# A change to a kernel

A Trainium2 kernel in Tile for eight cores. Each change is traced through the code before it is run; then its result is given, and at the end why.

## The inputs

From the reference program:

~~~python
kernel_name = 'mk_vit_tower_d1_tok_img4096_r4_60071d'
~~~

The reference program's inputs, by name, type and shape, before any split over the cores:

~~~text
x: bfloat16 [16, 128, 64, 2]
L0_tok_log_dt: bfloat16 [128]
L0_tok_B: bfloat16 [128, 64, 2]
L0_tok_inv_A_real: bfloat16 [128, 64]
L0_tok_A_imag: bfloat16 [128, 64]
L0_attn_wq: bfloat16 [4096, 1024]
L0_attn_wk: bfloat16 [1024, 1024]
L0_attn_wv: bfloat16 [1024, 1024]
L0_attn_wo: bfloat16 [1024, 4096]
L0_ffn_W: bfloat16 [1024, 1024]
L0_ffn_bias: bfloat16 [1024]
L0_ffn_A: bfloat16 [16, 16, 1024]
L0_ffn_Bf: bfloat16 [16, 1024, 16]
L0_ffn_coeffs: bfloat16 [16]
L0_ffn_scales: bfloat16 [16]
~~~

## The kernel

This version passes the check below. Lines that stand in the diff are not repeated here, as marked.

~~~python
import math
from contextlib import ExitStack
import numpy as np
# ... lines 4 to 15 stand in the diff
        "L0_tok_log_dt": (R8,),
        "L0_tok_B": (R8, None, None),
        "L0_tok_inv_A_real": (R8, None),
        "L0_tok_A_imag": (R8, None),
        "L0_attn_wq": (R8, None),
        "L0_attn_wk": (R8, None),
        "L0_attn_wv": (R8, None),
        "L0_attn_wo": (R8, None),
        "L0_ffn_W": (R8, None),
        "L0_ffn_Bf": (None, R8, None),
    }
# ... lines 27 to 323 stand in the diff
        nc.sync.dma_start(out=Bf_n[:], in_=ins["L0_ffn_Bf"][:, :, :].rearrange("e o r -> o e r"))
        wer = lp.tile([128, 4], BF, name="wer")
        for t in range(2):
            for i, nm in enumerate(("L0_ffn_coeffs", "L0_ffn_scales")):
                nc.sync.dma_start(
                    out=wer[:, 2 * i + t : 2 * i + t + 1],
# ... lines 330 to 341 stand in the diff
        V.tensor_copy(xc[:, :, 0], xT[:, :, 0].rearrange("p r a h -> p a r h"))
        S.activation(xc[:, :, 1], xT[:, :, 1].rearrange("p r a h -> p a r h"), ACT.Copy)
        V.tensor_tensor(xsq[:], xcf, xcf, op=ALU.mult)
        cosr = cp.tile([128, 2, 128], F32, name="cosr")
        sinr = cp.tile([128, 2, 128], BF, name="sinr")
        cos2 = cosr[:].rearrange("p c s -> p (c s)").unsqueeze(1).to_broadcast([128, 2, 256])
        sin2 = sinr[:].rearrange("p c s -> p (c s)").unsqueeze(1).to_broadcast([128, 2, 256])
        def two(ap):
            return ap.rearrange("p (k t) -> p k t", k=2)
        def project(w, g0, direct=False):
            p = pmm.tile([128, 512], F32, name="mm")
            for i in range(2):
                for a in range(8):
                    T.matmul(
                        p[:, i * 256 : (i + 1) * 256],
                        lhsT=w[:, g0 + i, a, :],
                        rhs=xT[:, :, :, a, :].rearrange("p r c h -> p c r h") if direct else xcf[:, a, :],
                        start=a == 0,
                        stop=a == 7,
                    )
            return p
        def rope(dst, p):
            rope2(dst, p, rope1(p))
        def rope1(p):
            qs = lw.tile([128, 512], BF, name="qs")
            S.activation(qs[0:64, :], p[64:128, :], ACT.Copy)
            S.activation(qs[64:128, :], p[0:64, :], ACT.Copy)
            return qs
        def rope2(dst, p, qs):
            m1 = lw.tile([128, 512], BF, name="m1")
            V.tensor_tensor(two(m1[:]), two(p[:]), cos2, op=ALU.mult)
            V.tensor_tensor(two(qs[:]), two(qs[:]), sin2, op=ALU.mult)
            G.tensor_tensor(dst, qs[:], m1[:], op=ALU.add)
        Kt = cp.tile([128, 8, 256], BF, name="Kt")
# ... lines 376 to 381 stand in the diff
                T.matmul(pst[:, i * 256 : (i + 1) * 256], lhsT=ones, rhs=src[:, a, :], start=a == 0, stop=a == 7)
        rstd = cp.tile([128, 256], F32, name="rstd")
        mean = cp.tile([128, 256], F32, name="mean")
# ... lines 385 to 399 stand in the diff
        prt = psc.tile([128, 512], F32, name="sc")
        for c in range(2):
# ... lines 402 to 408 stand in the diff
        V.tensor_copy(rT[:], prt[:, 0:2])
        for i in range(4):
            rope(kdst(2 * i), pk[i])
# ... lines 412 to 417 stand in the diff
                        p[:],
                        lhsT=xcf[:, a, c * 128 : (c + 1) * 128],
                        rhs=wv_all[:, q * 4 : q * 4 + 4, a, :],
                        start=a == 0,
                        stop=a == 7,
                    )
                S.activation(Vt[:, c, q * 512 : (q + 1) * 512], p[:], ACT.Copy, scale=rT[:, c : c + 1])
        attnT = lp.tile([128, 8, 4, 256], BF, name="attnT")
        scl = 1.0 / math.sqrt(128.0)
        units = [(j, g) for j in range(4) for g in (0, 2, 4, 6)]
        N = len(units)
        pq, Qs, PR, SU, PT, PO = {}, {}, {}, {}, {}, {}
        def proj(u):
            j, g = units[u]
            pq[u] = project(wq_all[j], g)
        def rope_a(u):
            pq[u] = pq[u], rope1(pq[u])
        def rope_b(u):
            Qs[u] = l3.tile([128, 512], BF, name="Q")
            rope2(Qs[u][:], *pq.pop(u))
        def ropeq(u):
            Qs[u] = l3.tile([128, 512], BF, name="Q")
            rope(Qs[u][:], pq.pop(u))
        def blk(i, c):
            return slice(i * 256 + c * 128, i * 256 + c * 128 + 128)
        IC = [(i, c) for i in range(2) for c in range(2)]
        def scores(u):
            j, g = units[u]
            ps = psc.tile([128, 512], F32, name="sc")
            Q = Qs.pop(u)
            for i, c in IC:
                T.matmul(
                    ps[:, blk(i, c)],
                    lhsT=Q[:, blk(i, c)],
                    rhs=Kt[:, g + i, c * 128 : (c + 1) * 128],
                    start=True,
                    stop=True,
                )
            return ps
        def softmax(u, ps):
            s = lw.tile([128, 512], F32, name="s")
            mx = l3.tile([128, 4], F32, name="mx")
            pr = l3.tile([128, 512], BF, name="pr")
            su = l3.tile([128, 4], F32, name="su")
            for n, (i, c) in enumerate(IC):
# ... lines 463 to 469 stand in the diff
                    op1=ALU.min,
                    accum_out=mx[:, n : n + 1],
                )
            for n, (i, c) in enumerate(IC):
                S.activation(
                    pr[:, blk(i, c)], s[:, blk(i, c)], ACT.Exp, scale=-1.0, bias=mx[:, n : n + 1],
                    accum_out=su[:, n : n + 1],
                )
            PR[u], SU[u] = pr, su
        def normalise(u):
            su = SU.pop(u)
            V.reciprocal(su[:], su[:])
            b = PR[u][:].rearrange("p (n k) -> p n k", n=4)
            G.tensor_tensor(b, b, su[:].unsqueeze(2).to_broadcast([128, 4, 128]), op=ALU.mult)
        def transpose(u):
            pT = ptr.tile([128, 1024], BF, name="tr")
            pr = PR.pop(u)
            for i, c in IC:
                T.transpose(pT[:, blk(i, c)], pr[:, blk(i, c)], ident)
            PT[u] = lw.tile([128, 512], BF, name="prT")
            V.tensor_copy(PT[u][:], pT[:, 0:512])
        def pv(u):
            j, g = units[u]
            po = psc.tile([128, 512], F32, name="sc")
            pT = PT.pop(u)
            for i, c in IC:
                T.matmul(
                    po[:, blk(i, c)],
                    lhsT=Vt[:, c, (g + i) * 128 : (g + i + 1) * 128],
                    rhs=pT[:, blk(i, c)],
                    start=True,
                    stop=True,
                )
            PO[u] = po
        def out_copy(u):
            j, g = units[u]
            if u % 2:
                V.tensor_copy(attnT[:, g : g + 2, j, :], two(PO.pop(u)[:]))
            else:
                S.activation(attnT[:, g : g + 2, j, :], two(PO.pop(u)[:]), ACT.Copy)
        cc3 = {}
        def open2():
            for j in (2, 3):
                wo_all.append(cp.tile([128, 8, 8, 128], BF, name=f"wo_all{j}", tag=("wv_all", "wk_all")[j - 2]))
            cc3["ww"] = cp.tile([128, 8, 8, 128], BF, name="ww_all", tag="wq_all0")
            cc3["cm"] = tc.collective(
                replica_groups=GROUPS, shared_outs=[wo_all[2][:], wo_all[3][:], cc3["ww"][:]], sems=3
# ... lines 517 to 523 stand in the diff
            V.tensor_tensor(wern[:], wer[:, 0:2], wer[:, 2:4], op=ALU.mult)
            for t in range(2):
                p = ptr.tile([128, 1024], BF, name="tr")
                T.transpose(p[:, 0:128], Bf_n[:, 8 * t : 8 * t + 8, :].rearrange("o e r -> o (e r)"), ident)
                V.tensor_scalar(BwT[:, t, :], p[:, 0:128], wern[:, t : t + 1], None, op0=ALU.mult)
        def ww_piece():
            s_ww = np_.tile([128, 1024], BF, name="snd")
            for q in range(2):
                p = psc.tile([128, 512], F32, name="sc")
                for i in range(4):
                    a = q * 4 + i
                    o = p[:, i * 128 : (i + 1) * 128]
                    T.matmul(o, lhsT=nat["ww"][:, a * 128 : (a + 1) * 128], rhs=ident, start=True, stop=False)
                    for t in range(2):
                        T.matmul(o, lhsT=A_n[:, t, a * 128 : (a + 1) * 128], rhs=BwT[:, t, :], start=False, stop=t == 1)
                V.tensor_copy(s_ww[:, q * 512 : (q + 1) * 512], p[:])
            ag(cc3["cc"], 2, cc3["ww"], s_ww)
            cc3["cm"].__exit__(None, None, None)
        pw = {}
        CH = [(jj, g) for jj in range(4) for g in range(8)]
        def wo_mm(c, q, n):
            if n == 0:
                pw[c, q] = pmm.tile([128, 512], F32, name="mm")
            jj, g = CH[n]
            T.matmul(
                pw[c, q][:],
                lhsT=attnT[:, g, jj, c * 128 : (c + 1) * 128],
                rhs=wo_all[g // 2][:, q * 4 : q * 4 + 4, (g % 2) * 4 + jj, :],
                start=n == 0,
                stop=False,
            )
        def residual(c, q):
            for i in range(4):
                a = q * 4 + i
                T.matmul(
                    pw[c, q][:, i * 128 : (i + 1) * 128],
                    lhsT=xcf[:, a, c * 128 : (c + 1) * 128],
                    rhs=ident,
                    start=False,
                    stop=i == 3,
                )
        early_wo = [(0, q, n) for q in range(2) for n in range(24)]
        def fill(k):
            for _ in range(min(k, len(early_wo))):
                wo_mm(*early_wo.pop(0))
        proj(0)
        proj(1)
        ropeq(0)
        proj(2)
        ropeq(1)
        for u in range(N + 3):
            if u < N:
                ps = scores(u)
            if 0 <= u - 3 < N and u % 2:
                out_copy(u - 3)
            if 0 <= u - 1 < N:
                normalise(u - 1)
            if u + 2 < N:
                rope_a(u + 2)
            if u < N:
                softmax(u, ps)
            if 0 <= u - 2 < N:
                transpose(u - 2)
            if 0 <= u - 3 < N and u % 2 == 0:
                out_copy(u - 3)
            if u + 2 < N:
                rope_b(u + 2)
            if u + 3 < N:
# ... lines 592 to 597 stand in the diff
            elif u == 4:
                wo_piece(3)
            elif u == 5:
                lora()
            elif u == 6:
                ww_piece()
            if 0 <= u - 2 < N:
                pv(u - 2)
        ww_all = cc3["ww"]
        fill(99)
        for q in range(2):
            for n in range(24, 32):
                wo_mm(0, q, n)
            residual(0, q)
        tail = cp.tile([128, 8192], BF, name="tail", tag="wq_all3")
        x2a = lp.tile([128, 2, 1024], BF, name="x2a", tag="A_n")
        og = [cp.tile([128, 8, 1024], BF, name=f"og{c}", tag=f"wq_all{c + 1}") for c in range(2)]
        st, mv, rs, h2b = {}, {}, {}, {}
        def stats(c, q):
            if q == 0:
                st[c] = wp.tile([128, 2, 6], F32, name="st")
            V.bn_stats(st[c][:, q, :], pw[c, q][:])
        def norm2(c):
# ... lines 621 to 627 stand in the diff
                    x2a[:, c, q * 512 : (q + 1) * 512], pw[c, q][:], mv[:, 0:1], rs[:],
                    op0=ALU.subtract, op1=ALU.mult,
                )
            h2b[c] = tail[:, c * 2048 : (c + 1) * 2048].bitcast(F32)
            for q in range(2):
                qs = slice(q * 512, q * 512 + 512)
                V.tensor_tensor(h2b[c][:, qs], pw[c, q][:], bias_b[:, qs], op=ALU.add)
        def x2t(c):
            p = ptr.tile([128, 1024], BF, name="tr")
            for a in range(8):
                T.transpose(p[:, a * 128 : (a + 1) * 128], x2a[:, c, a * 128 : (a + 1) * 128], ident)
            for q in range(2):
                b = 4096 + c * 1024 + q * 512
                S.activation(tail[:, b : b + 512], p[:, q * 512 : (q + 1) * 512], ACT.Copy)
        def ffn(c, q):
            x2T = tail[:, 4096 + c * 1024 : 5120 + c * 1024].rearrange("p (a t) -> p a t", a=8)
            os_ = tail[:, 6144 + c * 1024 + q * 512 : 6656 + c * 1024 + q * 512]
            p = psc.tile([128, 512], F32, name="sc")
            for a in range(8):
                T.matmul(
                    p[:], lhsT=x2T[:, a, :], rhs=ww_all[:, q * 4 : q * 4 + 4, a, :], start=a == 0, stop=a == 7
                )
            V.tensor_tensor(os_, p[:], h2b[c][:, q * 512 : (q + 1) * 512], op=ALU.add)
            return os_
        engs = [nc.sync, nc.scalar]
        with tc.collective(replica_groups=GROUPS, shared_outs=[o[:] for o in og], sems=4) as cc2:
            def send(c, q, os_):
                k = c * 2 + q
                qs = slice(q * 512, q * 512 + 512)
                inc = cc2.remote_dma_broadcast_einops(
                    og[c][:, :, qs], os_, remote_sem=cc2.sems[k], repeat="R p f -> S p R f"
                )
                cc2.wait_inc(cc2.sems[k], inc, acquire=[og[c][:, :, qs]])
                engs[k % 2].dma_start(
                    out=out[:, :, qs].rearrange("(r c) t d -> c t r d", c=2)[c], in_=og[c][:, :, qs]
                )
            stats(0, 0)
            stats(0, 1)
            for n in range(32):
                wo_mm(1, 0, n)
            residual(1, 0)
            norm2(0)
            stats(1, 0)
            x2t(0)
            for n in range(32):
                wo_mm(1, 1, n)
            residual(1, 1)
            stats(1, 1)
            o = ffn(0, 0)
            norm2(1)
            send(0, 0, o)
            o = ffn(0, 1)
            send(0, 1, o)
            x2t(1)
            for q in range(2):
                o = ffn(1, q)
                send(1, q, o)
        ctx.close()
        late.__exit__(None, None, None)
~~~

## The check

Each version is built for the chip and then run in the instruction-level simulator with its race detector on. The run must end, and the outputs must be finite and agree with the reference within bounds. A version can fail by a data race, a semaphore race, a deadlock, NaN or inf, wrong values, a read of memory that it has not written, or a refusal by the build. The simulator fills memory that was never written with NaN and refuses most reads of bytes that still belong to an earlier tile. Tile gives a tile its slot at its first write; tiles of one tag take their slots in the order in which the code first writes them, while other ready work may be reordered; a deadlock over slots is found when the kernel is built.

## Change 1, to the kernel above

~~~diff
--- before.py
+++ after.py
@@ -4,12 +4,16 @@
 from concourse import mybir
 F32 = mybir.dt.float32
 BF = mybir.dt.bfloat16
+I32 = mybir.dt.int32
 ACT = mybir.ActivationFunctionType
 ALU = mybir.AluOpType
 AX = mybir.AxisListType
+ET = mybir.EngineType
 R8 = ("core_a", "core_b", "hbm")
 GROUPS = [list(range(8))]
 MAGIC = 12582912.0
+TURN = 4294967296.0
+NK = 18
 def input_shard_spec():
     return {
         "x": (None, R8, None, None),
@@ -27,297 +31,305 @@
 def _consts():
     import ml_dtypes
     p = np.arange(128)
-    half = (p >= 64).astype(np.float64)
+    im = p >= 64
     inv = 1.0 / 10000.0 ** (np.arange(0, 128, 2, dtype=np.float64) / 128)
     ang = np.arange(128)[None, :] * inv[p % 64][:, None]
-    cos = np.cos(ang)
-    sin = np.sin(ang) * np.where(p < 64, -1.0, 1.0)[:, None]
-    mask = np.where(np.arange(128)[None, :] <= p[:, None], 0.0, -1e30)
-    f = np.zeros((128, 128 + 128 + 128 + 128 + 16 + 8), np.float32)
-    f[:, 0:128] = np.arange(128)[None, :]
-    f[:, 128:256] = cos
-    f[:, 256:384] = sin
-    f[:, 384:512] = mask
-    f[:, 512:520] = 128.0 * np.arange(8)[None, :]
-    f[:, 520:528] = 128.0 * np.arange(8)[None, :]
-    k = 528
-    f[:, k + 0] = np.where(half, 0.5, 0.25)
-    f[:, k + 1] = np.where(half, 0.0, 0.25)
-    f[:, k + 2] = np.where(half, 0.75, 0.0)
-    f[:, k + 3] = np.where(half, 0.0, -1.0)
-    f[:, k + 4] = np.where(half, 1.0, 0.0)
-    f[:, k + 5] = 1e-5
-    f[:, k + 6] = 0.25
-    f[:, k + 7] = 1.0
+    f = np.zeros((128, 384), np.float32)
+    f[:, 0:128] = np.cos(ang)
+    f[:, 128:256] = np.sin(ang) * np.where(p < 64, -1.0, 1.0)[:, None]
+    f[:, 256:384] = np.where(np.arange(128)[None, :] <= p[:, None], 0.0, -1e30)
     b = np.zeros((128, 256), np.float32)
     b[:, 0:128] = np.eye(128)
     b[:, 128:256] = 1.0 / 1024
-    return f, b.astype(ml_dtypes.bfloat16)
+    def q(t):
+        return np.int64(t * TURN).astype(np.uint32).view(np.int32)
+    k = np.concatenate([128 * np.arange(8), 128 * np.arange(8), [1, 1]])
+    c = np.zeros((128, 256), np.int32)
+    c[:, 0:7] = 2 ** np.arange(7)
+    c[:, 7:25] = k
+    c[:, 25:33] = q(0.25)
+    c[:64, 41] = q(0.25)
+    c[64:, 42] = q(0.75)
+    c[:, 43] = np.where(im, q(0.5), q(0.25))
+    g = c.view(np.float32)
+    g[:, 44:62] = k
+    g[:, 62] = np.where(im, 0.0, -1.0)
+    g[:, 63] = np.where(im, 1.0, 0.0)
+    g[:, 64] = 1e-5
+    g[:, 65] = 1.0
+    g[:, 128:256] = np.arange(128)
+    return f, b.astype(ml_dtypes.bfloat16), c
 def kernel(tc, ins, outs):
     nc = tc.nc
     ctx = ExitStack()
     V, S, G, T = nc.vector, nc.scalar, nc.gpsimd, nc.tensor
     out = outs[0]
-    cf_np, cb_np = _consts()
+    cf_np, cb_np, ci_np = _consts()
     cf_d = nc.inline_tensor(cf_np, name="cst_f")
     cb_d = nc.inline_tensor(cb_np, name="cst_b")
+    ci_d = nc.inline_tensor(ci_np, name="cst_i")
     with tc.sbuf_pool(name="const", bufs=1) as cp, tc.sbuf_pool(
         name="work", bufs=2
     ) as wp, tc.sbuf_pool(name="nat", bufs=3) as np_, tc.psum_pool(name="mm", bufs=4) as pmm, tc.psum_pool(
         name="sc", bufs=2
     ) as psc, tc.psum_pool(name="tr", bufs=2) as ptr:
-        cf = cp.tile([128, 536], F32, name="cf")
+        cf = cp.tile([128, 384], F32, name="cf")
         cb = cp.tile([128, 256], BF, name="cb")
+        ci = cp.tile([128, 256], I32, name="ci")
+        cif = ci[:].bitcast(F32)
         ident = cb[:, 0:128]
         ones = cb[:, 128:256]
-        iota = cf[:, 0:128]
-        K = 528
+        iota = cif[:, 128:256]
+        eps = cif[:, 64:65]
+        cmask = cf[:, 256:384]
         wv_all = cp.tile([128, 8, 8, 128], BF, name="wv_all")
         wk_all = cp.tile([128, 8, 8, 128], BF, name="wk_all")
         wq_all = [cp.tile([128, 8, 8, 128], BF, name=f"wq_all{j}") for j in range(4)]
         wo_all = [cp.tile([128, 8, 8, 128], BF, name=f"wo_all{j}") for j in range(2)]
         xT = cp.tile([128, 8, 2, 8, 16], BF, name="xT")
         shared = [wv_all, wk_all, *wq_all, *wo_all, xT]
-        prm_b = cp.tile([16, 320], BF, name="prm_b")
-        ld_b = cp.tile([128, 16], BF, name="ld_b")
-        xn = cp.tile([128, 2, 128], BF, name="xn")
-        nc.sync.dma_start(out=cf[:], in_=cf_d[:, :])
-        nc.scalar.dma_start(out=cb[:], in_=cb_d[:, :])
-        nc.scalar.dma_start(out=ld_b[:], in_=ins["L0_tok_log_dt"][:].partition_broadcast(128))
-        nc.sync.dma_start(out=prm_b[:, 0:64], in_=ins["L0_tok_inv_A_real"][:, :])
-        nc.sync.dma_start(out=prm_b[:, 64:128], in_=ins["L0_tok_A_imag"][:, :])
-        nc.sync.dma_start(out=prm_b[:, 128:256], in_=ins["L0_tok_B"][:, :, :].rearrange("h n r -> h (n r)"))
-        nc.scalar.dma_start(
-            out=xn[:],
-            in_=ins["x"][:, :, :, :].rearrange("(t c) h n r -> (c h) t (n r)", t=2)
-            if False
-            else ins["x"][:, :, :, :].rearrange("c h n r -> (c h) (n r)").rearrange("(t p) f -> p t f", p=128),
-        )
+        bias_b = cp.tile([128, 1024], BF, name="bias_b")
+        early = tc.sbuf_pool(name="early", bufs=1)
+        ep = early.__enter__()
+        ctx.enter_context(tc.manual_schedule(engines={ET.PE, ET.Activation, ET.DVE, ET.Pool}))
+        ld_b = ep.tile([128, 16], BF, name="ld_b")
+        prm_b = ep.tile([16, 4, 2, 64], BF, name="prm_b")
+        xn = ep.tile([128, 2, 2, 128], BF, name="xn")
         nat = {}
         def load_nat(name, ap):
             t = np_.tile([128, 1024], BF, name="nat")
             nc.sync.dma_start(out=t[:], in_=ap)
             nat[name] = t
-        bias_b = cp.tile([128, 1024], BF, name="bias_b")
-        early = tc.sbuf_pool(name="early", bufs=1)
-        ep = early.__enter__()
-        dt = cp.tile([128, 16], F32, name="dt")
-        S.activation(dt[:], ld_b[:], ACT.Exp)
+        S.dma_start(out=cb[:], in_=cb_d[:, :])
+        S.dma_start(out=ld_b[:], in_=ins["L0_tok_log_dt"][:].partition_broadcast(128))
+        for i, nm in enumerate(("L0_tok_inv_A_real", "L0_tok_A_imag")):
+            nc.sync.dma_start(out=prm_b[:, i], in_=ins[nm][:, :].unsqueeze(1).to_broadcast([16, 2, 64]))
+        nc.sync.dma_start(
+            out=prm_b[:, 2:4].rearrange("h a b n -> h (a b n)").rearrange("h (a f) -> h a f", a=2),
+            in_=ins["L0_tok_B"][:, :, :].rearrange("h n r -> h (n r)").unsqueeze(1).to_broadcast([16, 2, 128]),
+        )
+        S.dma_start(out=ci[:], in_=ci_d[:, :])
+        load_nat("wk", ins["L0_attn_wk"][:, :])
+        xrow = ins["x"][:, :, :, :].rearrange("c h n r -> (c h) (n r)").rearrange("(t p) f -> p t f", p=128)
+        for t in range(2):
+            nc.sync.dma_start(out=xn[:, t], in_=xrow[:, t].unsqueeze(1).to_broadcast([128, 2, 128]))
+        load_nat("wv", ins["L0_attn_wv"][:, :])
+        load_nat("wq0", ins["L0_attn_wq"][0:128, :])
+        nc.sync.dma_start(out=cf[:], in_=cf_d[:, :])
+        snds = {}
+        def centre_sum(name):
+            dst = snds[name] = np_.tile([128, 1024], BF, name="snd")
+            nm = snds[name + "m"] = wp.tile([128, 1], F32, name="nmean")
+            S.activation(dst[:], nat[name][:], ACT.Copy, scale=-1.0 / 1024, accum_out=nm[:])
+        def centre(name):
+            w = nat[name]
+            V.tensor_scalar(w[:], w[:], snds[name + "m"][:], None, op0=ALU.add)
+        def flip(name):
+            p = snds[name + "p"] = ptr.tile([128, 1024], BF, name="tr")
+            for a in range(8):
+                T.transpose(p[:, a * 128 : (a + 1) * 128], nat[name][:, a * 128 : (a + 1) * 128], ident)
+        def evict(name, eng):
+            if name not in snds:
+                snds[name] = np_.tile([128, 1024], BF, name="snd")
+            p = snds.pop(name + "p")
+            if eng is V:
+                V.tensor_copy(snds[name][:], p[:])
+            else:
+                S.activation(snds[name][:], p[:], ACT.Copy)
+        def ag(cc, k, dst, src):
+            inc = cc.remote_dma_broadcast_einops(
+                dst[:].rearrange("p r a o -> p r (a o)"), src[:], remote_sem=cc.sems[k], repeat="R p f -> S p R f"
+            )
+            cc.wait_inc(cc.sems[k], inc, acquire=[dst[:]])
+        cm1 = tc.collective(replica_groups=GROUPS, shared_outs=[t[:] for t in shared], sems=9)
+        cc1 = cm1.__enter__()
+        sem_of = {"wk": 0, "wv": 2, "wq0": 3, "wq1": 4, "wq2": 5, "wq3": 6, "wo0": 7, "wo1": 8}
+        dst_of = {"wk": wk_all, "wv": wv_all, "wo0": wo_all[0], "wo1": wo_all[1]}
+        dst_of.update({f"wq{j}": wq_all[j] for j in range(4)})
+        def send1(name):
+            ag(cc1, sem_of[name], dst_of[name], snds.pop(name))
+        sm = ep.tile([128, 24, 16], F32, name="sm")
+        def s_(i, n=1):
+            return sm[:, i] if n == 1 else sm[:, i : i + n]
+        dt = s_(0)
+        S.activation(dt, ld_b[:], ACT.Exp)
         pt = psc.tile([128, 512], F32, name="sc")
-        prm = ep.tile([128, 4, 16], F32, name="prm")
-        srcs = [
-            prm_b[:, 0:64],
-            prm_b[:, 64:128],
-            prm_b[:, 128:256].rearrange("h (n r) -> h n r", r=2)[:, :, 0],
-            prm_b[:, 128:256].rearrange("h (n r) -> h n r", r=2)[:, :, 1],
-        ]
-        dup = ep.tile([16, 4, 2, 64], BF, name="dup")
-        for i, s in enumerate(srcs):
-            V.tensor_copy(dup[:, i, :, :], s.unsqueeze(1).to_broadcast([16, 2, 64]))
         for i in range(4):
             T.matmul(
                 pt[:, i * 16 : (i + 1) * 16],
-                lhsT=dup[:, i, :, :].rearrange("h a n -> h (a n)"),
+                lhsT=prm_b[:, i].rearrange("h a n -> h (a n)")
+                if i < 2
+                else prm_b[:, 2:4].rearrange("h a b n -> h (a b n)").rearrange("h (m r) -> h m r", r=2)[:, :, i - 2],
                 rhs=ident[0:16, 0:16],
                 start=True,
                 stop=True,
             )
-        V.tensor_copy(prm[:].rearrange("p a h -> p (a h)"), pt[:, 0:64])
-        ai, Br, Bi = prm[:, 1, :], prm[:, 2, :], prm[:, 3, :]
-        sm = ep.tile([128, 24, 16], F32, name="sm")
-        def s_(i):
-            return sm[:, i, :]
-        ar, dar, f0, E, t0, t1, rden = (s_(i) for i in range(7))
-        S.activation(ar, prm[:, 0, :], ACT.Exp)
-        V.tensor_scalar(ar, ar, -1.0, None, op0=ALU.mult)
-        V.tensor_tensor(dar, ar, dt[:], op=ALU.mult)
-        V.tensor_tensor(t0, ai, dt[:], op=ALU.mult)
-        V.tensor_scalar(t0, t0, 1.0 / (2 * math.pi), None, op0=ALU.mult)
-        V.tensor_scalar(t1, t0, MAGIC, MAGIC, op0=ALU.add, op1=ALU.subtract)
-        V.tensor_tensor(f0, t0, t1, op=ALU.subtract)
-        ph = ep.tile([128, 16, 128], F32, name="ph")
-        pu = ep.tile([128, 16, 128], F32, name="pu")
-        V.tensor_tensor(
-            ph[:],
-            f0.unsqueeze(2).to_broadcast([128, 16, 128]),
-            iota.unsqueeze(1).to_broadcast([128, 16, 128]),
-            op=ALU.mult,
-        )
-        V.tensor_scalar(pu[:], ph[:], cf[:, K : K + 1], MAGIC, op0=ALU.add, op1=ALU.add)
-        V.scalar_tensor_tensor(
-            ph[:].rearrange("p h b -> p (h b)"),
-            in0=pu[:].rearrange("p h b -> p (h b)"),
-            scalar=MAGIC,
-            in1=ph[:].rearrange("p h b -> p (h b)"),
-            op0=ALU.subtract,
-            op1=ALU.subtract,
-        )
-        pa = ep.tile([128, 16, 18], F32, name="pa")
-        pau = ep.tile([128, 16, 18], F32, name="pau")
-        V.tensor_tensor(
-            pa[:, :, 0:16],
-            f0.unsqueeze(2).to_broadcast([128, 16, 16]),
-            cf[:, 512:528].unsqueeze(1).to_broadcast([128, 16, 16]),
-            op=ALU.mult,
-        )
-        V.tensor_scalar(pa[:, :, 0:8], pa[:, :, 0:8], 0.25, None, op0=ALU.add)
-        V.tensor_scalar(pa[:, :, 16], f0, cf[:, K + 1 : K + 2], None, op0=ALU.add)
-        V.tensor_scalar(pa[:, :, 17], f0, cf[:, K + 2 : K + 3], None, op0=ALU.add)
-        V.tensor_scalar(pau[:], pa[:], MAGIC, MAGIC, op0=ALU.add, op1=ALU.subtract)
-        V.tensor_tensor(pa[:], pa[:], pau[:], op=ALU.subtract)
+        ar, prm, t0, t1 = s_(1), s_(2, 3), s_(5), s_(6)
+        ai, Br, Bi = s_(2), s_(3), s_(4)
+        Fi = ep.tile([128, 16], I32, name="Fi")
+        S.activation(ar, pt[:, 0:16], ACT.Exp)
+        V.tensor_copy(prm.rearrange("p a h -> p (a h)"), pt[:, 16:64])
+        centre_sum("wk")
+        V.scalar_tensor_tensor(t0, in0=ai, scalar=TURN / (2 * math.pi), in1=dt, op0=ALU.mult, op1=ALU.mult)
+        V.tensor_scalar(t1, t0, MAGIC * TURN, MAGIC * TURN, op0=ALU.add, op1=ALU.subtract)
+        V.tensor_tensor(Fi[:], t0, t1, op=ALU.subtract)
+        dar = s_(7)
+        V.scalar_tensor_tensor(dar, in0=ar, scalar=-1.0, in1=dt, op0=ALU.mult, op1=ALU.mult)
+        FK = ep.tile([128, 7, 16], I32, name="FK")
+        pa = ep.tile([128, NK, 16], I32, name="pa")
+        G.tensor_tensor(
+            FK[:], Fi[:].unsqueeze(1).to_broadcast([128, 7, 16]),
+            ci[:, 0:7].unsqueeze(2).to_broadcast([128, 7, 16]), op=ALU.mult,
+        )
+        ph = ep.tile([128, 128, 16], I32, name="ph")
+        V.tensor_copy(ph[:, 0], ci[:, 43:44].to_broadcast([128, 16]))
+        for e in range(7):
+            k = 1 << e
+            V.tensor_tensor(
+                ph[:, k : 2 * k], ph[:, 0:k], FK[:, e].unsqueeze(1).to_broadcast([128, k, 16]), op=ALU.add
+            )
         mb = ep.tile([128, 16, 128], BF, name="mb")
-        for h in range(16):
+        dm = ep.tile([128, 8, 128], F32, name="dm")
+        pm = ep.tile([128, NK, 16], F32, name="pm")
+        G.tensor_tensor(
+            pm[:], dar.unsqueeze(1).to_broadcast([128, NK, 16]),
+            cif[:, 44:62].unsqueeze(2).to_broadcast([128, NK, 16]), op=ALU.mult,
+        )
+        G.tensor_tensor(
+            dm[:], dar[:, 8:16].unsqueeze(2).to_broadcast([128, 8, 128]),
+            iota.unsqueeze(1).to_broadcast([128, 8, 128]), op=ALU.mult,
+        )
+        G.tensor_tensor(
+            pa[:], Fi[:].unsqueeze(1).to_broadcast([128, NK, 16]),
+            ci[:, 7:25].unsqueeze(2).to_broadcast([128, NK, 16]), op=ALU.mult,
+        )
+        G.tensor_tensor(pa[:], pa[:], ci[:, 25:43].unsqueeze(2).to_broadcast([128, NK, 16]), op=ALU.add)
+        for h in range(8):
             S.activation(mb[:, h, :], iota, ACT.Exp, scale=dar[:, h : h + 1])
-        ma = ep.tile([128, 16, 8], F32, name="ma")
-        V.tensor_tensor(
-            ma[:],
-            dar.unsqueeze(2).to_broadcast([128, 16, 8]),
-            cf[:, 512:520].unsqueeze(1).to_broadcast([128, 16, 8]),
-            op=ALU.mult,
-        )
-        S.activation(ma[:], ma[:], ACT.Exp)
-        S.activation(E, dar, ACT.Exp)
-        vb = ep.tile([128, 16, 128], BF, name="vb")
-        ph2pi = s_(20)[:, 0:1]
-        V.tensor_scalar(ph2pi, cf[:, K : K + 1], 2 * math.pi, None, op0=ALU.mult)
-        S.activation(pa[:], pa[:], ACT.Sin, scale=2 * math.pi)
-        S.activation(vb[:], ph[:], ACT.Sin, scale=-2 * math.pi, bias=ph2pi)
-        V.tensor_tensor(vb[:], vb[:], mb[:], op=ALU.mult)
-        X1, X2, U1, U2, G1, G2 = (s_(i) for i in range(7, 13))
-        V.tensor_tensor(X1, E, pa[:, :, 16], op=ALU.mult)
-        V.tensor_scalar(X1, X1, cf[:, K + 3 : K + 4], None, op0=ALU.add)
-        V.tensor_tensor(X2, E, pa[:, :, 17], op=ALU.mult)
-        V.tensor_scalar(X2, X2, cf[:, K + 4 : K + 5], None, op0=ALU.add)
-        V.tensor_tensor(t0, ar, ar, op=ALU.mult)
-        V.tensor_tensor(t1, ai, ai, op=ALU.mult)
-        V.tensor_tensor(t0, t0, t1, op=ALU.add)
-        V.reciprocal(rden, t0)
-        V.tensor_scalar(rden, rden, 2.0, None, op0=ALU.mult)
-        def lin(o, a, p, b, q, op):
-            V.tensor_tensor(t0, a, p, op=ALU.mult)
-            V.tensor_tensor(t1, b, q, op=ALU.mult)
-            V.tensor_tensor(o, t0, t1, op=op)
-        lin(U1, X1, ar, X2, ai, ALU.add)
-        lin(U2, X1, ai, X2, ar, ALU.subtract)
-        V.tensor_tensor(U1, U1, rden, op=ALU.mult)
-        V.tensor_tensor(U2, U2, rden, op=ALU.mult)
-        lin(G1, Br, U1, Bi, U2, ALU.add)
-        lin(G2, Br, U2, Bi, U1, ALU.subtract)
-        W1 = cp.tile([128, 16, 8], BF, name="W1")
-        W2 = cp.tile([128, 16, 8], BF, name="W2")
-        wa = ep.tile([128, 4, 16, 8], F32, name="wa")
-        ca, sa = pa[:, :, 0:8], pa[:, :, 8:16]
-        g1b = G1.unsqueeze(2).to_broadcast([128, 16, 8])
-        g2b = G2.unsqueeze(2).to_broadcast([128, 16, 8])
-        V.tensor_tensor(wa[:, 0], g1b, ca, op=ALU.mult)
-        V.tensor_tensor(wa[:, 1], g2b, sa, op=ALU.mult)
-        V.tensor_tensor(wa[:, 2], g2b, ca, op=ALU.mult)
-        V.tensor_tensor(wa[:, 3], g1b, sa, op=ALU.mult)
-        V.tensor_tensor(wa[:, 0], wa[:, 0], wa[:, 1], op=ALU.add)
-        V.tensor_tensor(wa[:, 2], wa[:, 2], wa[:, 3], op=ALU.subtract)
-        V.tensor_tensor(W1[:], wa[:, 0], ma[:], op=ALU.mult)
-        V.tensor_tensor(W2[:], wa[:, 2], ma[:], op=ALU.mult)
+        S.activation(pm[:], pm[:], ACT.Exp)
+        S.activation(mb[:, 8:16], dm[:], ACT.Exp)
+        al, be, u0, u1 = s_(8), s_(9), s_(10), s_(11)
+        G.tensor_tensor(u0, ar, ar, op=ALU.mult)
+        G.tensor_tensor(u1, ai, ai, op=ALU.mult)
+        G.tensor_tensor(u0, u0, u1, op=ALU.add)
+        centre("wk")
+        flip("wk")
+        V.reciprocal(s_(12), u0)
+        V.tensor_scalar(s_(12), s_(12), 2.0, None, op0=ALU.mult)
+        evict("wk", V)
         xri = ep.tile([128, 2, 16, 16], BF, name="xri")
-        xd = ep.tile([128, 2, 2, 2, 64], BF, name="xd")
-        for t in range(2):
-            for r in range(2):
-                V.tensor_copy(
-                    xd[:, t, r, :, :],
-                    xn[:, t, :].rearrange("p (n r) -> p n r", r=2)[:, :, r].unsqueeze(1).to_broadcast([128, 2, 64]),
-                )
         px = psc.tile([128, 512], F32, name="sc")
         for t in range(2):
             for r in range(2):
                 T.matmul(
                     px[:, (r * 2 + t) * 128 : (r * 2 + t + 1) * 128],
-                    lhsT=xd[:, t, r, :, :].rearrange("p a n -> p (a n)"),
+                    lhsT=xn[:, t].rearrange("p a f -> p (a f)").rearrange("p (m r) -> p m r", r=2)[:, :, r],
                     rhs=ident,
                     start=True,
                     stop=True,
                 )
-        S.activation(
-            xri[:].rearrange("p r h c -> p r c h"),
-            px[:].rearrange("p (r c h) -> p r c h", r=2, c=16),
-            ACT.Copy,
-        )
-        P12 = ep.tile([128, 2, 16, 8, 16], BF, name="P12", tag="pu")
-        P1, P2 = P12[:, 0], P12[:, 1]
-        for P, r, W in ((P1, 0, W1), (P2, 1, W2)):
-            for a in range(2):
-                hs = slice(a * 8, a * 8 + 8)
-                V.tensor_tensor(
-                    P[:, hs],
-                    xri[:, r, hs].unsqueeze(2).to_broadcast([128, 8, 8, 16]),
-                    W[:, hs].unsqueeze(3).to_broadcast([128, 8, 8, 16]),
-                    op=ALU.mult,
-                )
-        for a in range(2):
-            hs = slice(a * 8, a * 8 + 8)
-            V.tensor_tensor(P1[:, hs], P1[:, hs], P2[:, hs], op=ALU.add)
+        V.tensor_copy(
+            xri[:].rearrange("p r h c -> p r c h"), px[:].rearrange("p (r c h) -> p r c h", r=2, c=16)
+        )
+        ap_, ip_ = s_(13), s_(14)
+        G.tensor_tensor(ap_, ar, s_(12), op=ALU.mult)
+        G.tensor_tensor(ip_, ai, s_(12), op=ALU.mult)
+        G.tensor_tensor(u0, Br, ap_, op=ALU.mult)
+        G.tensor_tensor(u1, Bi, ip_, op=ALU.mult)
+        G.tensor_tensor(al, u1, u0, op=ALU.subtract)
+        G.tensor_tensor(u0, Br, ip_, op=ALU.mult)
+        G.tensor_tensor(u1, Bi, ap_, op=ALU.mult)
+        G.tensor_tensor(be, u0, u1, op=ALU.add)
+        G.tensor_copy(s_(10), al)
+        send1("wk")
+        SC = 2 * math.pi / TURN * (1 - 2.0**-22)
+        zs = ep.tile([128, NK, 16], F32, name="zs")
+        vb = ep.tile([128, 16, 128], BF, name="vb")
+        S.activation(zs[:], pa[:], ACT.Sin, scale=SC)
+        for k in range(2):
+            hs = slice(k * 8, k * 8 + 8)
+            S.activation(vb[:, hs], ph[:, :, hs].rearrange("p b h -> p h b"), ACT.Sin, scale=SC)
+        V.tensor_tensor(zs[:], zs[:], pm[:], op=ALU.mult)
+        X = zs[:, 16:18]
+        V.tensor_tensor(X, X, cif[:, 62:64].unsqueeze(2).to_broadcast([128, 2, 16]), op=ALU.add)
+        xa, xb, G1, G2 = s_(16, 2), s_(18, 2), s_(20), s_(21)
+        V.tensor_tensor(xa, X, s_(8, 2), op=ALU.mult)
+        V.tensor_tensor(xb, X, s_(9, 2), op=ALU.mult)
+        V.tensor_tensor(G1, s_(16), s_(17), op=ALU.add)
+        V.tensor_tensor(G2, s_(18), s_(19), op=ALU.subtract)
+        zc, zn = zs[:, 0:8], zs[:, 8:16]
+        g1b = G1.unsqueeze(1).to_broadcast([128, 8, 16])
+        g2b = G2.unsqueeze(1).to_broadcast([128, 8, 16])
+        wa = ep.tile([128, 4, 8, 16], F32, name="wa")
+        Wd = ep.tile([128, 2, 16, 8, 2], BF, name="Wd")
+        def dup(i):
+            return wa[:, i].unsqueeze(3).to_broadcast([128, 8, 16, 2])
+        P = ep.tile([128, 2, 16, 8, 16], BF, name="P")
+        def product(r, k):
+            hs = slice(k * 8, k * 8 + 8)
+            V.tensor_tensor(
+                P[:, r, hs].rearrange("p h a c -> p (h a c)"),
+                xri[:, r, hs].unsqueeze(2).to_broadcast([128, 8, 8, 16]),
+                Wd[:, r, hs].rearrange("p h a t -> p (h a) t").unsqueeze(2).to_broadcast([128, 64, 8, 2]),
+                op=ALU.mult,
+            )
+        V.tensor_tensor(wa[:, 0], g1b, zc, op=ALU.mult)
+        V.tensor_tensor(wa[:, 1], g2b, zn, op=ALU.mult)
+        V.tensor_tensor(wa[:, 2], g2b, zc, op=ALU.mult)
+        V.tensor_tensor(wa[:, 3], g1b, zn, op=ALU.mult)
+        V.tensor_tensor(Wd[:, 0].rearrange("p h a t -> p a h t"), dup(0), dup(1), op=ALU.add)
+        V.tensor_tensor(Wd[:, 1].rearrange("p h a t -> p a h t"), dup(2), dup(3), op=ALU.subtract)
+        G.tensor_tensor(vb[:, 8:16], vb[:, 8:16], mb[:, 8:16], op=ALU.mult)
+        product(0, 0)
+        V.tensor_tensor(vb[:, 0:8], vb[:, 0:8], mb[:, 0:8], op=ALU.mult)
+        product(1, 0)
         xs = ep.tile([128, 16, 8, 16], BF, name="xs")
-        for q in range(4):
+        def kernel_mm(q):
             pk = pmm.tile([128, 512], F32, name="mm")
             for i in range(4):
                 h = q * 4 + i
-                T.matmul(
-                    pk[:, i * 128 : (i + 1) * 128],
-                    lhsT=vb[:, h, :],
-                    rhs=P1[:, h].rearrange("p a c -> p (a c)"),
-                    start=True,
-                    stop=True,
-                )
+                for r in range(2):
+                    T.matmul(
+                        pk[:, i * 128 : (i + 1) * 128],
+                        lhsT=vb[:, h, :],
+                        rhs=P[:, r, h].rearrange("p a c -> p (a c)"),
+                        start=r == 0,
+                        stop=r == 1,
+                    )
+            return pk
+        def kernel_out(q, pk, eng):
             o = xs[:, :, :, q * 4 : q * 4 + 4]
             i_ = pk[:].rearrange("p (h a c) -> p c a h", h=4, a=8)
-            if q % 2:
+            if eng is V:
                 V.tensor_copy(o, i_)
             else:
                 S.activation(o, i_, ACT.Copy)
-        def prep(name, centre, alt):
-            w = nat[name]
-            dst = np_.tile([128, 1024], BF, name="snd")
-            if centre:
-                nm = wp.tile([128, 1], F32, name="nmean")
-                V.tensor_reduce(nm[:], w[:], axis=AX.X, op=ALU.add)
-                V.tensor_scalar(nm[:], nm[:], -1.0 / 1024, None, op0=ALU.mult)
-                V.tensor_scalar(w[:], w[:], nm[:], None, op0=ALU.add)
-            p = ptr.tile([128, 1024], BF, name="tr")
-            for a in range(8):
-                T.transpose(p[:, a * 128 : (a + 1) * 128], w[:, a * 128 : (a + 1) * 128], ident)
-            if alt:
-                V.tensor_copy(dst[:], p[:])
-            else:
-                S.activation(dst[:], p[:], ACT.Copy)
-            return dst
-        def ag(cc, k, dst, src):
-            inc = cc.remote_dma_broadcast_einops(
-                dst[:].rearrange("p r a o -> p r (a o)"), src[:], remote_sem=cc.sems[k], repeat="R p f -> S p R f"
-            )
-            cc.wait_inc(cc.sems[k], inc, acquire=[dst[:]])
-        with tc.collective(replica_groups=GROUPS, shared_outs=[t[:] for t in shared], sems=9) as cc:
-            load_nat("wk", ins["L0_attn_wk"][:, :])
-            load_nat("wv", ins["L0_attn_wv"][:, :])
-            ag(cc, 0, wk_all, prep("wk", True, 1))
-            inc = cc.remote_dma_broadcast_einops(
-                xT[:].rearrange("p r c a h -> p r (c a h)"),
-                xs[:].rearrange("p (s c) a h -> p s (c a h)", s=8),
-                remote_sem=cc.sems[1],
-                rearrange="R p s f -> s p R f",
-            )
-            cc.wait_inc(cc.sems[1], inc, acquire=[xT[:]])
-            ag(cc, 2, wv_all, prep("wv", True, 0))
-            for j in range(4):
-                load_nat(f"wq{j}", ins["L0_attn_wq"][j * 128 : (j + 1) * 128, :])
-                ag(cc, 3 + j, wq_all[j], prep(f"wq{j}", True, j % 2))
-            for j in range(2):
-                load_nat(f"wo{j}", ins["L0_attn_wo"][:, j * 1024 : (j + 1) * 1024])
-                ag(cc, 7 + j, wo_all[j], prep(f"wo{j}", False, j % 2))
+        pk0, pk1 = kernel_mm(0), kernel_mm(1)
+        kernel_out(0, pk0, S)
+        kernel_out(1, pk1, S)
+        product(0, 1)
+        product(1, 1)
+        pk2, pk3 = kernel_mm(2), kernel_mm(3)
+        kernel_out(2, pk2, S)
+        kernel_out(3, pk3, V)
+        inc = cc1.remote_dma_broadcast_einops(
+            xT[:].rearrange("p r c a h -> p r (c a h)"),
+            xs[:].rearrange("p (s c) a h -> p s (c a h)", s=8),
+            remote_sem=cc1.sems[1],
+            rearrange="R p s f -> s p R f",
+        )
+        cc1.wait_inc(cc1.sems[1], inc, acquire=[xT[:]])
+        for i, nm in enumerate(("wv", "wq0")):
+            centre_sum(nm)
+            centre(nm)
+            flip(nm)
+            evict(nm, V if i else S)
+            send1(nm)
         early.__exit__(None, None, None)
         late = tc.sbuf_pool(name="late", bufs=1)
         lp = late.__enter__()
         lw = ctx.enter_context(tc.sbuf_pool(name="latew", bufs=2))
         l3 = ctx.enter_context(tc.sbuf_pool(name="late3", bufs=3))
-        ET = mybir.EngineType
-        ctx.enter_context(tc.manual_schedule(engines={ET.PE, ET.Activation, ET.DVE, ET.Pool}))
         A_n = lp.tile([128, 2, 1024], BF, name="A_n")
         nc.sync.dma_start(out=A_n[:], in_=ins["L0_ffn_A"][:, :, :].rearrange("(t e) r d -> (e r) t d", t=2))
         Bf_n = lp.tile([128, 16, 16], BF, name="Bf_n")
@@ -330,12 +342,20 @@
                     in_=ins[nm][8 * t : 8 * t + 8].unsqueeze(1).to_broadcast([8, 16]).unsqueeze(2),
                 )
         nc.sync.dma_start(out=bias_b[:], in_=ins["L0_ffn_bias"][:].partition_broadcast(128))
-        for nm, ap in (
-            ("wo2", ins["L0_attn_wo"][:, 2048:3072]),
-            ("wo3", ins["L0_attn_wo"][:, 3072:4096]),
-            ("ww", ins["L0_ffn_W"][:, :]),
-        ):
+        wsrc = {f"wq{j}": ins["L0_attn_wq"][j * 128 : (j + 1) * 128, :] for j in range(1, 4)}
+        wsrc.update({f"wo{j}": ins["L0_attn_wo"][:, j * 1024 : (j + 1) * 1024] for j in range(4)})
+        wsrc["ww"] = ins["L0_ffn_W"][:, :]
+        for nm, ap in wsrc.items():
             load_nat(nm, ap)
+        def prep(nm, mid, ev):
+            if nm[:2] == "wq":
+                centre_sum(nm)
+                centre(nm)
+            mid()
+            flip(nm)
+            evict(nm, ev)
+        def nop():
+            pass
         xc = cp.tile([128, 8, 2, 8, 16], BF, name="xc")
         xcf = xc[:].rearrange("p a c r h -> p a (c r h)")
         xsq = lp.tile([128, 8, 256], BF, name="xsq")
@@ -376,6 +396,8 @@
         def kdst(g):
             return Kt[:, g : g + 2, :].rearrange("p g t -> p (g t)")
         pk = [project(wk_all, 0, True), project(wk_all, 2, True)]
+        prep("wq1", nop, V)
+        send1("wq1")
         pst = psc.tile([128, 512], F32, name="sc")
         for i, src in enumerate((xcf, xsq)):
             for a in range(8):
@@ -385,15 +407,15 @@
         V.tensor_copy(mean[:], pst[:, 0:256])
         V.tensor_tensor(mean[:], mean[:], mean[:], op=ALU.mult)
         V.tensor_tensor(rstd[:], pst[:, 256:512], mean[:], op=ALU.subtract)
-        S.activation(rstd[:], rstd[:], ACT.Ln, bias=cf[:, K + 5 : K + 6])
+        S.activation(rstd[:], rstd[:], ACT.Ln, bias=eps)
         S.activation(rstd[:], rstd[:], ACT.Exp, scale=-0.5)
         V.tensor_tensor(
             cosr[:], rstd[:].rearrange("p (c s) -> p c s", c=2),
-            cf[:, 128:256].unsqueeze(1).to_broadcast([128, 2, 128]), op=ALU.mult,
+            cf[:, 0:128].unsqueeze(1).to_broadcast([128, 2, 128]), op=ALU.mult,
         )
         V.tensor_tensor(
             sinr[:], rstd[:].rearrange("p (c s) -> p c s", c=2),
-            cf[:, 256:384].unsqueeze(1).to_broadcast([128, 2, 128]), op=ALU.mult,
+            cf[:, 128:256].unsqueeze(1).to_broadcast([128, 2, 128]), op=ALU.mult,
         )
         pk += [project(wk_all, 4), project(wk_all, 6)]
         rT = cp.tile([128, 2], F32, name="rT")
@@ -402,7 +424,7 @@
             T.matmul(
                 prt[:, c : c + 1],
                 lhsT=rstd[0:1, c * 128 : (c + 1) * 128],
-                rhs=cf[0:1, K + 7 : K + 8],
+                rhs=cif[0:1, 65:66],
                 start=True,
                 stop=True,
             )
@@ -412,6 +434,9 @@
         Vt = cp.tile([128, 2, 1024], BF, name="Vt")
         for c in range(2):
             for q in range(2):
+                if c == 1:
+                    prep(f"wq{q + 2}", nop, V)
+                    send1(f"wq{q + 2}")
                 p = pmm.tile([128, 512], F32, name="mm")
                 for a in range(8):
                     T.matmul(
@@ -463,7 +488,7 @@
                 V.tensor_tensor_reduce(
                     out=s[:, blk(i, c)],
                     in0=ps[:, blk(i, c)],
-                    in1=cf[:, 384:512],
+                    in1=cmask,
                     scale=-scl,
                     scalar=3.0e38,
                     op0=ALU.add,
@@ -517,7 +542,8 @@
             )
             cc3["cc"] = cc3["cm"].__enter__()
         def wo_piece(j):
-            ag(cc3["cc"], j - 2, wo_all[j], prep(f"wo{j}", False, j % 2))
+            prep(f"wo{j}", nop, V)
+            ag(cc3["cc"], j - 2, wo_all[j], snds.pop(f"wo{j}"))
         BwT = lp.tile([128, 2, 128], BF, name="BwT")
         def lora():
             wern = lp.tile([128, 2], F32, name="wern")
@@ -592,6 +618,11 @@
                 proj(u + 3)
             else:
                 fill(8 if u < N else 12)
+            if u < 2:
+                prep(f"wo{u}", nop, V)
+                send1(f"wo{u}")
+                if u == 1:
+                    cm1.__exit__(None, None, None)
             if u == 2:
                 open2()
                 wo_piece(2)
@@ -621,7 +652,7 @@
             mv = wp.tile([128, 2], F32, name="mv")
             V.bn_aggr(mv[:], st[c][:])
             rs = wp.tile([128, 1], F32, name="rs")
-            S.activation(rs[:], mv[:, 1:2], ACT.Ln, bias=cf[:, K + 5 : K + 6])
+            S.activation(rs[:], mv[:, 1:2], ACT.Ln, bias=eps)
             S.activation(rs[:], rs[:], ACT.Exp, scale=-0.5)
             for q in range(2):
                 V.tensor_scalar(
~~~

### Trace

1. Hunks in order.
   - Constants: `cf` shrinks to 384 columns; a new int32 table `ci` [128,256] carries integer phases and, bitcast, floats.
   - Setup: `manual_schedule` moves ahead of the early phase; `prm_b`, `xn`, `ld_b` go to the early pool with duplicated rows loaded by DMA.
   - `prep` is split into `centre_sum`, `centre`, `flip`, `evict`; collective 1 (9 semaphores) stays open until u == 1.
   - Phases become int32 turns (`Fi`, `FK`, `ph`, `pa`); `P1 + P2` becomes two accumulating matmuls.
   - wq1..3 and wo0..1 are sent later; mask, eps and cos/sin columns are renumbered.

2. Column map of `ci`. `c[:, 0:7]` holds 1..64 for `FK`. `c[:, 7:25]` holds 18 integers, matching NK = 18. Offsets start at 25: columns 25..32 are a quarter turn for entries 0..7, and entries 16 and 17 sit at 41 and 42, as `c[:64, 41]` and `c[64:, 42]` set. Column 43 seeds `ph`. Float columns 44..61 repeat k, 62..63 are the X offsets, 64 is eps, 65 is 1.0, 128..255 iota. No overlap. `cf` now has cos at 0, sin at 128, mask at 256, and the late reads use exactly those.

3. Loads before reads. `prm_b[:, 0]` and `[:, 1]` get two copies of 64; `prm_b[:, 2:4]` gets 256 elements as two copies of the 128-long (n r) row. The lhsT for i = 2 takes every second of 256 elements: 128 columns, first copy then second, so partitions p and p+64 agree. `xn[:, t]` works the same way. Every byte has a DMA writer.

4. Does the algebra for G1, G2 keep its signs? Old `ar` was negative; now `ar = a` is positive and `dar = -a*dt`. With ar = -a, the old G1 is X1(Bi·ai − Br·a) + X2(Br·ai + Bi·a). New `al` = u1 − u0 = Bi·ip − Br·ap, and `be` = Br·ip + Bi·ap. G1 = X1·al + X2·be. Old G2 is X1·be − X2·al. `s_(9, 2)` is slots 9 and 10, be and the copy of al, and `G2` subtracts 19 from 18. Slot 10 was `u0`, but `G.tensor_copy(s_(10), al)` follows the last read of `u0`. The values match.

5. W and kernel factors. Wd[0] = G1·zc + G2·zn and Wd[1] = G2·zc − G1·zn, as before, with the exponential already in `zs`. Entries 16, 17 of `pm` use k = 1, which replaces `E`. `product` views `Wd` as [64, 8 by step 0, 2] and `xri` as [8, 8 by step 0, 16]; both cover 1024 elements in order h, a, c, so the output flattening agrees. Three free dimensions at most.

6. Accumulation in PSUM. `kernel_mm` issues r = 0 with start, r = 1 without, on the same 128 columns before moving to the next i. The next start clears the bank's bits, but the earlier group is closed and the data remains. The Trainium skill's PSUM page says such a clear touches bits, not data. Nothing reopens.

7. Integer range. `Fi` comes from `t0 - t1`, where MAGIC·TURN = 1.5·2^55 rounds to multiples of 2^32, so |Fi| ≤ 2^31. `FK` multiplies on Pool by up to 64 and needs wrapping. Pool add is exact and wrapping according to the GPSIMD page; for the multiply the Trainium skill does not say. The `ph` doubling runs on VectorE: k = 1 writes row 1 = row 0 + FK[0]; e = 3 writes rows 8..15; e = 6 writes rows 64..127. All 128 rows are written before Sin.

8. Can these VectorE adds leave int32 range? Imaginary rows start at −2^31, so a negative FK[0] already gives less than −2^31. The VectorE page says integers are converted to fp32 and exact only below 2^24. By that account rounding would cost at most about 256 of 2^32 per add, harmless. What the conversion back does with an out-of-range sum is not stated: wrapping gives the right phase, saturation a wrong one. The Pool multiply has the same dependence, and the doubling structure only makes sense if the add wraps. The page settles neither case, so this stays the main exposure.

9. Sin range. SC = 2π/2^32·(1 − 2^-22); an int32 of magnitude 2^31 maps just inside π. The shrink shifts a phase by under 1e-6. Fine.

10. Centring. `accum_out` sums w·(−1/1024) in fp32, giving minus the mean; `centre` adds it to the weights. The scratch output in `snd` is overwritten by `evict` before `send1`. wo tiles skip centring and get their `snd` tile in `evict`.

11. Slots under manual order. `nat` has 3: wk, wv, wq0, then wq1 waits for wk's flip, long issued. Loads wq1..3, wo0..3, ww follow consumption order: wq1 after the first projections, wq2 and wq3 in the c = 1 trips, wo0 at u = 0, wo1 at u = 1, wo2 at u = 2. `mm` has 4: pk0..pk3 are evacuated before the four K projections, and those are roped before the V projections. `tr` and `sc` are drained in order. No cycle appears.

12. Collectives. Semaphores 0..8 are each used once: wk 0, xT 1, wv 2, wq0..3 3..6, wo 7..8. `cm1` exits at u == 1, `open2` runs at u == 2. The wq_all0 slot is reused there; its last reader is `proj(3)` at u = 0. wq1 arrives before `proj(4)` at u = 1, through acquire in `wait_inc`. `early_wo` reads wo only after those sends.

13. Early pool space is about 8 KiB each for `ph` and `P`, 4 each for `mb`, `dm`, `vb`, `xs`, and small tiles, against the former `ph` plus `pu` of 16 KiB; growth is small. Pool operands are all SBUF.

14. Weighing. The riskiest new access is the int32 phase chain of steps 7 and 8. No printed line closes it; only its consistent design, with seeds, power table and the SC guard all built for wrap, supports it. If it saturates, the outputs would be finite and wrong. Algebra, slots, semaphores and tables hold, so a pass is the forecast, with wrong values the alternative.

Verdict before the run: it passes the check (chance of passing: 60 in 100).

### Result

The version was refused by the build.

~~~text
ValueError: Not enough space for pool "early" with 43.40625 kb per partition, max_allocated=0 in MemoryType.SB. There was 43 kb per partition left
Pool allocated at kernel.py:109
~~~

## Trying a fix

The message says that pool "early" wants 43.40625 kb per partition and only 43 kb is left. With bufs=1 and no shared tags every `ep` tile adds up: `ph` and `P` 8192 bytes each; `mb`, `dm`, `vb`, `xs` 4096 each; `wa` 2048; `sm` 1536; `pa`, `pm`, `zs` 1152 each; `prm_b`, `xn`, `xri`, `Wd` 1024 each; `FK` 448, `Fi` 64, `ld_b` 32. That is 44448 bytes, 43.40625 kb, so 416 bytes are missing. Change 1 removed the old `tag="pu"` reuse and added `dm`, which step 13 called small growth. A repair must overlap two tiles with disjoint lives. `dm` is last read by the Exp into `mb[:, 8:16]`; `vb` has the same size and is first written later, also by ScalarE.

~~~diff
--- before.py
+++ after.py
@@ -245,5 +245,5 @@
         SC = 2 * math.pi / TURN * (1 - 2.0**-22)
         zs = ep.tile([128, NK, 16], F32, name="zs")
-        vb = ep.tile([128, 16, 128], BF, name="vb")
+        vb = ep.tile([128, 16, 128], BF, name="vb", tag="dm")
         S.activation(zs[:], pa[:], ACT.Sin, scale=SC)
         for k in range(2):
~~~

Sharing the tag takes 4096 bytes off, leaving 40352 bytes, 39.40625 kb, under the 43 kb left. The first write of `vb` waits only for the Exp that reads `dm`, earlier in the same fixed ScalarE order, so no slot deadlock arises. The late pools gain room, since the constant pool shrank. The build error hid every run-time question: integer adds on VectorE beyond the int32 range and the Pool multiply may still give wrong values. Chance of passing: 66 in 100.

The patched version passed the check.

The pass confirms the sum and the shared slot; it does not show how a chip converts the overflowing sums, since the patched version was not run on one. The patch cures the fault and gives up nothing: ScalarE already runs that Exp first. Two words are too strong. "must overlap": a smaller or moved tile would serve too. "waits only": the first Sin into `vb` also reads `ph`, so it waits for VectorE's adds.

## Why change 1 failed

The build adds one slot for each tag of this `bufs=1` pool and compares sizes alone; instruction order does not enter. Before the change the early tiles took 38400 bytes, which fitted. Losing `tag="pu"` cost nothing: `P12` shared the 8192 bytes of `pu`, and `P` alone takes the same. New tiles brought 10016 bytes, among them `pm`, `zs` and `Wd`, while dropped ones such as `dup`, `pau` and `xd` freed 3968.

On a chip. The build refuses this version, so no program exists and nothing reaches a chip.

The trace in hindsight. Step 13 went wrong: "against the former `ph` plus `pu` of 16 KiB; growth is small." It compared a few large tiles and added nothing up. The pool grew by 6048 bytes. The constant pool shrank by 1344 bytes: 1760 bytes of `prm_b`, `ld_b`, `xn`, `dt`, `W1` and `W2` left it, while `cf` and `ci` together grew by 416.

The limit could be approached from the print. The Trainium skill's SBUF page gives about 208 KiB usable per partition. The visible tiles of "const", "work" and "nat" come to about 168800 bytes, leaving near 44190, already too little for the early pool. The limit that the build reports is about 160 bytes lower still, a difference the print does not explain.

Step 14 repeats the error when it forecasts a pass with no sum of the pool's bytes behind it. The integer-wrap exposure of steps 7 and 8 did not cause this result. The patched version keeps those lines unchanged and passed the check, which settles nothing about the chip's conversion.

To carry over. When a change adds tiles to an SBUF pool or moves tiles into it, add for every tag of that pool its largest tile in bytes per partition, padded to a multiple of 32, times `bufs`, and compare the sum with what the other open pools leave, instead of comparing only the large tiles.
